# A change to a kernel

A Trainium2 kernel in raw Bass. Each change is traced through the code before it is run; then its result is given, and at the end why.

## The reference

~~~python
import numpy as np
import jax
import jax.numpy as jnp
def _softmax(x, axis=-1):
    return jax.nn.softmax(x, axis=axis)
def _gelu(x):
    return jax.nn.gelu(x, approximate=True)
def _silu(x):
    return jax.nn.silu(x)
def _sigmoid(x):
    return jax.nn.sigmoid(x)
def _layernorm(x, axis=-1, eps=1e-05):
    m = jnp.mean(x, axis=axis, keepdims=True)
    v = jnp.var(x, axis=axis, keepdims=True)
    return (x - m) / jnp.sqrt(v + eps)
def _scatter_add(tgt, idx, src, axis=0):
    return tgt.at[idx].add(src)
def _segment_sum(src, seg, n):
    return jax.ops.segment_sum(src, seg, n)
kernel_name = 'mk_adj_resnorm_d1_adj_r2_5ab0a3'
def setup_inputs(seed: int=0):
    np.random.seed(seed)
    _w = jnp.asarray
    def _rec_inputs():
        import jax
        import jax.numpy as jnp
        _gk = jax.random.key(seed)
        x = -0.0002928 + 1 * jax.random.normal(jax.random.fold_in(_gk, 1), (8192, 256), jnp.float32)
        _a = jax.random.bernoulli(jax.random.fold_in(_gk, 2), 0.00195312, (8192, 8192))
        _a = jnp.logical_or(_a, jnp.swapaxes(_a, -1, -2))
        _a = jnp.logical_or(_a, jnp.eye(8192, dtype=bool))
        _af = _a.astype(jnp.float32)
        _af = _af * jax.random.uniform(jax.random.fold_in(_gk, 3), (8192, 8192), jnp.float32, 0.05, 1)
        adj = _af
        return (x, adj)
    x, adj = _rec_inputs()
    def _L0_gnn_setup():
        import jax, jax.numpy as jnp
        import numpy as np
        EPS = 1e-08
        key = jax.random.key(seed)
        k1, k2, k3, k4 = jax.random.split(key, 4)
        N, IN, OUT = (4096, 256, 256)
        x = jax.random.normal(k1, (N, IN), dtype=jnp.float32)
        adj = jax.random.uniform(k2, (N, N), dtype=jnp.float32)
        W = jax.random.normal(k3, (OUT, IN), dtype=jnp.float32) * (1.0 / np.sqrt(IN))
        b = jax.random.normal(k4, (OUT,), dtype=jnp.float32) * 0.01
        return {'x': x, 'adj': adj, 'W': W, 'b': b}
    _L0_gnn_all = _L0_gnn_setup()
    _L0_gnn_in = {k: v for k, v in _L0_gnn_all.items() if k in ('W', 'b')}
    del _L0_gnn_all
    return {'x': x, 'adj': adj, 'L0_gnn_W': _L0_gnn_in['W'], 'L0_gnn_b': _L0_gnn_in['b']}
def reference(x, adj, L0_gnn_W, L0_gnn_b):
    import jax
    import jax.numpy as jnp
    def _L0_gnn_ref(x, adj, W, b):
        import jax, jax.numpy as jnp
        import numpy as np
        EPS = 1e-08
        deg = adj.sum(axis=1)
        dis = (deg + EPS) ** (-0.5)
        a_norm = dis[:, None] * adj * dis[None, :]
        h = a_norm @ x
        return h @ W.T + b
    x = _layernorm(x + _L0_gnn_ref(x, adj, L0_gnn_W, L0_gnn_b), axis=-1)
    return x
_drawn_inputs = setup_inputs
def setup_inputs(seed=0):
    import zlib
    import numpy as np
    out = dict(_drawn_inputs(seed))
    spreads = {}
    factors = {'L0_gnn_b': 6.272}
    for name, (base, spread) in spreads.items():
        noise = np.random.default_rng([zlib.crc32(name.encode()), seed]).standard_normal(out[name].shape)
        drawn = base * np.exp(spread * noise) if base else spread * noise
        out[name] = jnp.asarray(drawn.astype(out[name].dtype))
    for name, factor in factors.items():
        out[name] = (out[name] * factor).astype(out[name].dtype)
    return out
~~~

## The kernel

This version passes the check below. Lines that stand in the diff are not repeated here, as marked.

~~~python
import concourse.bass as bass
from concourse import mybir
from concourse.alu_op_type import AluOpType as ALU
from contextlib import ExitStack
F32 = mybir.dt.float32
F32R = mybir.dt.float32r
ACT = mybir.ActivationFunctionType
AX_X = mybir.AxisListType.X
P = 128
N = 8192
D = 256
Q = 32
PANELS = N // P
TILES = 8
CHUNKS = PANELS // TILES
GROUPS = CHUNKS
CW = TILES * P
QUARTERS = 4
QW = N // QUARTERS
QT = QW // P
ROWGROUPS = P // Q
RING = 3
DEG_EPS = 1e-8
# ... lines 24 to 42 stand in the diff
    ctx = ExitStack()
    with ctx:
        def sb(name, shape, dt=F32):
            return ctx.enter_context(nc.sbuf_tensor(name, shape, dt))
        def sem(name):
            return ctx.enter_context(nc.semaphore(name))
        raw = sb("raw", [P, QUARTERS, QW])
        tr = sb("tr", [P, 2, CW])
        hi = sb("hi", [P, RING, CW], F32R)
        lo = sb("lo", [P, RING, CW], F32R)
        y = sb("y", [P, PANELS, 2 * D], F32R)
        wt_sb = sb("wt_sb", [P, 2, D])
        xt_sb = sb("xt_sb", [P, 2, P])
        bias_sb = sb("bias_sb", [P, D])
        same_row = sb("same_row", [P, Q])
        minus_half = sb("minus_half", [P, 1])
        ones = sb("ones", [P, 1])
        sums = sb("sums", [P, 2, QUARTERS, ROWGROUPS])
        row_sum = sb("row_sum", [P, ROWGROUPS])
        spread = sb("spread", [P, ROWGROUPS, Q])
# ... lines 63 to 70 stand in the diff
        var_eps = sb("var_eps", [P, 1])
        rstd = sb("rstd", [P, 1])
        prod = ctx.enter_context(nc.psum_tensor("prod", [P, 2, 2 * D], F32))
        y_ps = ctx.enter_context(nc.psum_tensor("y_ps", [P, 2 * D], F32))
# ... lines 75 to 81 stand in the diff
        consts_made = sem("consts_made")
        summed = [sem(f"summed{k}") for k in range(QUARTERS)]
        transposed = sem("transposed")
        hi_done = sem("hi_done")
        lo_done = sem("lo_done")
        chunk_used = sem("chunk_used")
        row_sum_done = sem("row_sum_done")
        spread_done = sem("spread_done")
        fold_done = sem("fold_done")
        deg_done = sem("deg_done")
        dis_done = sem("dis_done")
        y_ps_done = sem("y_ps_done")
        y_hi_done = sem("y_hi_done")
        y_done = sem("y_done")
        half_read = sem("half_read")
        prod_read = sem("prod_read")
        spill_out = sem("spill_out")
        res_done = sem("res_done")
        z_done = sem("z_done")
        stats_done = sem("stats_done")
        mean_var_done = sem("mean_var_done")
        var_done = sem("var_done")
        rstd_done = sem("rstd_done")
        out_done = sem("out_done")
        out_stored = sem("out_stored")
        block = ctx.enter_context(nc.Block())
        def wait_apart(eng, semaphore, count):
            eng.compute_val(count)
# ... lines 110 to 124 stand in the diff
                sp.dma_start(raw[:, k, :], adj_rows[p, k, :, :]).then_inc(rows_in[k], 16)
            def wait_quarter_used(g, p, q, k):
                wait_apart(sp, summed[k], p + 1)
                if g > 2 * k:
                    wait_apart(sp, transposed, rows_base(g) + q * g + min(g, 2 * k + 2))
            for k in range(QUARTERS):
                load_quarter(0, k)
            for g in range(GROUPS):
                last = g == GROUPS - 1
                with sp.Fori(0, TILES - 1 if last else TILES) as q:
                    p = g * TILES + q
# ... lines 136 to 155 stand in the diff
            pool.dma_start(bias_sb[:, :], bias).then_inc(const_in, 16)
            pool.dma_start(xt_sb[:, :, :], x_t[0, :, :, :]).then_inc(xt_in, 16)
            pool.memset(minus_half[:, :], -0.5).then_inc(consts_made, 1)
            pool.memset(ones[:, :], 1.0).then_inc(consts_made, 1)
            pool.memset(same_row[:, :], 0.0).then_inc(consts_made, 1)
            for a in range(ROWGROUPS):
                pool.wait_ge(consts_made, 3 + a)
                pool.affine_select(out=same_row[:, :], in_=same_row[:, :], compare_op=ALU.not_equal, fill=1.0,
                                   base=-Q * a, pattern=[[-1, Q]], channel_multiplier=1).then_inc(consts_made, 1)
            def powers(p):
                wait_apart(pool, deg_done, p + 1)
                pool.tensor_tensor(dis[:, bass.ds(p, 1)], deg_col[:, :], minus_half[:, :], ALU.pow)\
                    .then_inc(dis_done, 1)
            def store_partial(p):
                pool.wait_ge(prod_read, p - TILES + 1)
                pool.dma_start(partial[p, :, :], spill[:, :]).then_inc(spill_out, 16)
            def load_xt(p):
                pool.wait_ge(y_ps_done, p)
                pool.dma_start(xt_sb[:, :, :], x_t[p, :, :, :]).then_inc(xt_in, 16)
            with pool.Fori(1, TILES + 1) as p:
                powers(p - 1)
                load_xt(p)
            with pool.Fori(TILES + 1, PANELS) as p:
                powers(p - 1)
                load_xt(p)
# ... lines 181 to 230 stand in the diff
            def y_high(p):
                act.wait_ge(dis_done, p + 1)
                act.wait_ge(y_ps_done, p + 1)
                act.activation(y[:, p, 0:D], y_ps[:, 0:D], ACT.Copy, scale=dis[:, bass.ds(p, 1)])\
# ... lines 235 to 268 stand in the diff
            def transpose(g, n0, c):
                split = n0 + c - 1 if c >= 2 else n0
                if not isinstance(split, int) or split > 0:
                    dve.wait_ge(lo_done, split)
                k, h = c // 2, c % 2 * TILES
                blocks = raw[:, k, :].rearrange("p (r t c) -> p t r c", r=ROWGROUPS, c=Q)[:, h:h + TILES]
                dve.transpose(tr[:, c % 2, :].rearrange("p (t r c) -> p t r c", t=TILES, c=Q), blocks)\
                    .then_inc(transposed, 1)
            def low_part(src, n, slot):
# ... lines 278 to 286 stand in the diff
                dve.tensor_reduce(row_sum[:, :], sums[:, p % 2, :, :].rearrange("p k r -> p r k"), AX_X, ALU.add)\
                    .then_inc(row_sum_done, 1)
                dve.wait_ge(row_sum_done, p + 1)
                if not isinstance(p, int) or p > 0:
                    dve.wait_ge(fold_done, p)
                dve.tensor_tensor(spread[:, :, :], same_row[:, None, :].to_broadcast([P, ROWGROUPS, Q]),
                                  row_sum[:, :, None].to_broadcast([P, ROWGROUPS, Q]), ALU.mult)\
                    .then_inc(spread_done, 1)
            def degrees(p):
                dve.wait_ge(fold_done, p + 1)
                if not isinstance(p, int) or p > 0:
                    dve.wait_ge(dis_done, p)
                dve.tensor_scalar(deg_col[:, :], deg_ps[:, 0:1], DEG_EPS, None, ALU.add).then_inc(deg_done, 1)
            def y_low(p):
                dve.wait_ge(y_hi_done, p + 1)
                dve.scalar_tensor_tensor(out=y[:, p, D:2 * D], in0=y_ps[:, 0:D], scalar=dis[:, bass.ds(p, 1)],
                                         in1=y[:, p, 0:D].bitcast(F32), op0=ALU.mult, op1=ALU.subtract)\
                    .then_inc(y_done, 1)
            def save_partial(p, chunks):
                m = p - TILES
                dve.wait_ge(chunk_used, chunks)
                if not isinstance(m, int) or m > 0:
                    dve.wait_ge(spill_out, 16 * m)
                dve.tensor_copy(spill[:, :], prod[:, p % 2, D:2 * D]).then_inc(half_read, 1)
                dve.wait_ge(half_read, m + 1)
# ... lines 312 to 395 stand in the diff
                pe.wait_ge(spread_done, p + 1)
                if not isinstance(p, int) or p > 0:
                    pe.wait_ge(deg_done, p)
                pe.matmul(deg_ps[:, 0:1], spread[:, :, :].rearrange("p r c -> p (r c)"), ones[:, :],
                          start=True, stop=True).then_inc(fold_done, 1)
            def x_w(p):
                pe.wait_ge(xt_in, 16 * (p + 1))
                if not isinstance(p, int) or p > 0:
                    pe.wait_ge(y_done, p)
                for h in range(2):
                    ins = pe.matmul(y_ps[:, 0:D], xt_sb[:, h, :], wt_sb[:, h, :], start=h == 0, stop=h == 1)
                ins.then_inc(y_ps_done, 1)
            def multiply(bank, n, slot, c, first, last):
                pe.wait_ge(lo_done, n + 1)
                for t in range(TILES):
                    tile = c * TILES + t
                    cols = slice(t * P, (t + 1) * P)
                    def by_high(stop):
                        return pe.matmul(prod[:, bank, :], hi[:, slot, cols], y[:, tile, :],
                                         start=first and t == 0, stop=stop)
                    def by_low():
                        return pe.matmul(prod[:, bank, D:2 * D], lo[:, slot, cols], y[:, tile, 0:D],
                                         start=False, stop=False)
                    if t < TILES - 1:
                        by_high(False)
                        by_low()
                    else:
                        by_low()
# ... lines 424 to 465 stand in the diff
    from concourse import mybir as _mybir
    from concourse.bass_utils import run_bass_kernel_spmd as _run
    x, adj, w, b = (_np.asarray(a) for a in (x, adj, L0_gnn_W, L0_gnn_b))
    arrays = {
        "adj_rows": _np.ascontiguousarray(
            adj.reshape(PANELS, ROWGROUPS, Q, QUARTERS, QT, ROWGROUPS, Q).transpose(0, 3, 5, 2, 1, 4, 6)
        ).reshape(PANELS, QUARTERS, P, QW),
        "adj_cols": _np.ascontiguousarray(
            adj.reshape(PANELS, P, CHUNKS, TILES, P).transpose(0, 2, 4, 3, 1)
        ).reshape(PANELS, CHUNKS, P, CW),
        "x": _np.ascontiguousarray(x),
        "x_t": _np.ascontiguousarray(x.reshape(PANELS, P, 2, P).transpose(0, 3, 2, 1)),
        "w_t": _np.ascontiguousarray(w.reshape(D, 2, P).transpose(2, 1, 0)),
        "bias": _np.ascontiguousarray(_np.broadcast_to(b, (P, D))),
    }
    nc = _bacc.Bacc("TRN2", target_bir_lowering=False, num_devices=1)
    f32 = _mybir.dt.float32
    ins = {k: nc.dram_tensor(k, a.shape, f32, kind="ExternalInput").ap() for k, a in arrays.items()}
    out = nc.dram_tensor("out", (N, D), f32, kind="ExternalOutput").ap()
    partial = nc.dram_tensor("partial", (PANELS, P, D), f32).ap()
    gnn_kernel(nc, out=out, partial=partial, **ins)
    r = _run(nc, [arrays], core_ids=[0])
    return r.results[0]["out"]
~~~

## The check

Each version is built for the chip and then run in the instruction-level simulator with its race detector on. The run must end, and the outputs must be finite and agree with the reference within bounds. A version can fail by a data race, a semaphore race, a deadlock, NaN or inf, wrong values, a read of memory that it has not written, or a refusal by the build. The simulator fills memory that was never written with NaN and refuses most reads of bytes that still belong to an earlier tile.

## Change 1, to the kernel above

~~~diff
--- before.py
+++ after.py
@@ -24,19 +24,28 @@
 NORM_EPS = 1e-5
 FIRST_CHUNKS = TILES * sum(range(GROUPS))
 FIRST_PANELS = PANELS - TILES
-LOOKBACK = 8
-def dve_sums(g):
-    return (0, 2) if g <= 2 else (0,)
+TURN = CHUNKS + 1
+FOLD_AFTER = 0
+SPREAD_AFTER, SAVE_AFTER, DEGREES_AFTER, Y_AFTER = 0, 1, 3, 5
 def rows_base(g):
     return TILES * sum(range(g))
-def cols_unroll(g):
-    return {4: 2, 5: 2, 6: 4, 7: 8}.get(g, 1)
 def cols_base(g):
-    return FIRST_CHUNKS + TILES * sum(CHUNKS - k for k in range(g))
-def back(t, turn):
-    same = [s for s in range(turn) if s % RING == t % RING]
-    earlier = [s for s in same if s < t]
-    return min(RING, t - earlier[-1] if earlier else t + turn - same[-1])
+    return FIRST_CHUNKS + TILES * TURN * g
+def ring_slot(t, period):
+    return 1 if period > 1 and period % RING == 1 and t == period - 1 else t % RING
+def ring_distances():
+    periods = [("rows", g, g) for g in range(1, GROUPS)] + [("cols", g, TURN) for g in range(GROUPS // 2)]
+    used, n, found = {}, 0, {}
+    for sweep, g, period in periods:
+        least = [RING] * period
+        for _ in range(TILES):
+            for t in range(period):
+                slot = ring_slot(t, period)
+                least[t] = min(least[t], n - used.get(slot, -RING))
+                used[slot] = n
+                n += 1
+        found[sweep, g] = least
+    return found
 def gnn_kernel(nc, adj_rows, adj_cols, x, x_t, w_t, bias, out, partial):
     x_panels = x.rearrange("(n p) d -> n p d", p=P)
     out_panels = out.rearrange("(n p) d -> n p d", p=P)
@@ -63,8 +72,9 @@
         deg_col = sb("deg_col", [P, 1])
         dis = sb("dis", [P, PANELS])
         spill = sb("spill", [P, D])
-        res = sb("res", [P, 2, D])
-        part = sb("part", [P, 2, D])
+        raw_more = sb("raw_more", [P, CW])
+        res = tr[:, 0, :].rearrange("p (i j d) -> p i j d", i=2, j=2)
+        part = tr[:, 1, :].rearrange("p (i j d) -> p i j d", i=2, j=2)
         z = sb("z", [P, 2, D])
         stats = sb("stats", [P, 6])
         mean_var = sb("mean_var", [P, 2])
@@ -75,7 +85,7 @@
         deg_ps = ctx.enter_context(nc.psum_tensor("deg_ps", [P, 2 * D], F32))
         unused = ctx.enter_context(nc.psum_tensor("unused", [P, ROWGROUPS, QW // ROWGROUPS], F32))
         rows_in = [sem(f"rows_in{k}") for k in range(QUARTERS)]
-        cols_in = [sem(f"cols_in{k}") for k in range(LOOKBACK)]
+        cols_in = [sem(f"cols_in{k}") for k in range(TURN)]
         const_in = sem("const_in")
         xt_in = sem("xt_in")
         res_in = sem("res_in")
@@ -110,15 +120,14 @@
             eng.wait_ge(consts_made, 3 + ROWGROUPS)
             eng.wait_ge(semaphore, count)
         def raw_chunk(slot):
-            return raw[:, slot // 2, slot % 2 * CW:(slot % 2 + 1) * CW]
-        def cols_slot(g, t):
-            turns = [(TILES // cols_unroll(k), cols_unroll(k) * (CHUNKS - k)) for k in range(g)]
-            slot = (sum(chunks for _, chunks in turns) + t) % LOOKBACK
-            loads = start = 0
-            for n, chunks in turns:
-                loads += n * sum((start + s) % LOOKBACK == slot for s in range(chunks))
-                start += chunks
-            return slot, loads
+            return raw[:, slot // 2, slot % 2 * CW:(slot % 2 + 1) * CW] if slot < CHUNKS else raw_more[:, :]
+        distances = ring_distances()
+        def turn_chunk(g, t):
+            return (0, g + t) if t < CHUNKS - g else (1, t - 1)
+        def turn_panels(g, i):
+            return g * TILES + i, (GROUPS - 1 - g) * TILES + i
+        def res_loads(g, i):
+            return (3 * TILES if g > 0 else 0) + max(g - 1, 0) * 4 * TILES + (4 if g > 0 else 3) * (i + 1)
         @block.sync
         def _(sp):
             def load_quarter(p, k):
@@ -136,20 +145,37 @@
                     for k in range(QUARTERS):
                         wait_quarter_used(g, p, q, k)
                         load_quarter(p + 1, k)
-            def load_chunk(p, c, slot):
-                sp.dma_start(raw_chunk(slot), adj_cols[p, c, :, :]).then_inc(cols_in[slot], 16)
-            for c in range(CHUNKS):
-                if c % 2 == 0:
-                    wait_quarter_used(GROUPS - 1, PANELS - 1, TILES - 1, c // 2)
-                load_chunk(0, c, cols_slot(0, c)[0])
-            for g in range(GROUPS):
-                unroll, per_panel = cols_unroll(g), CHUNKS - g
-                turn = unroll * per_panel
-                with sp.Fori(1 if g == 0 else 0, TILES // unroll) as i:
-                    for t in range(turn):
-                        wait_apart(sp, lo_done, cols_base(g) + i * turn + t + 1 - turn)
-                        load_chunk(g * TILES + i * unroll + t // per_panel, g + t % per_panel,
-                                   cols_slot(g, t)[0])
+            def load_chunk(g, i, t):
+                j, c = turn_chunk(g, t)
+                sp.dma_start(raw_chunk(t), adj_cols[turn_panels(g, i)[j], c, :, :]).then_inc(cols_in[t], 16)
+            def load_res(g, i):
+                turn = g * TILES + i
+                if not isinstance(turn, int) or turn > 0:
+                    wait_apart(sp, res_in, 16 * res_loads(g, i - 1))
+                if not isinstance(turn, int) or turn > 1:
+                    wait_apart(sp, z_done, 2 * turn - 2)
+                for j, p in enumerate(turn_panels(g, i)):
+                    sp.dma_start(res[:, i % 2, j, :], x_panels[p, :, :]).then_inc(res_in, 16)
+                    if g > 0 or j > 0:
+                        sp.dma_start(part[:, i % 2, j, :], partial[p, :, :]).then_inc(res_in, 16)
+            load_chunk(0, 0, TURN - 1)
+            for t in range(CHUNKS):
+                if t % 2 == 0:
+                    wait_quarter_used(GROUPS - 1, PANELS - 1, TILES - 1, t // 2)
+                load_chunk(0, 0, t)
+            sp.wait_ge(lo_done, FIRST_CHUNKS)
+            sp.wait_ge(spill_out, 16 * FIRST_PANELS)
+            load_res(0, 0)
+            def load_turn(g, i):
+                for t in range(TURN):
+                    wait_apart(sp, lo_done, cols_base(g) + (i - 1) * TURN + t + 1)
+                    load_chunk(g, i, t)
+                    if t == 2:
+                        load_res(g, i)
+            load_turn(0, 1)
+            for g in range(GROUPS // 2):
+                with sp.Fori(2 if g == 0 else 0, TILES) as i:
+                    load_turn(g, i)
         @block.gpsimd
         def _(pool):
             pool.dma_start(wt_sb[:, :, :], w_t).then_inc(const_in, 16)
@@ -181,50 +207,37 @@
                 store_partial(p - 1)
             powers(PANELS - 1)
             store_partial(PANELS - 1)
-            pool.wait_ge(spill_out, 16 * FIRST_PANELS)
-            def load_res(p, with_partial):
-                pool.dma_start(res[:, p % 2, :], x_panels[p, :, :]).then_inc(res_in, 16)
-                pool.dma_start(part[:, p % 2, :], partial[p if with_partial else TILES, :, :])\
-                    .then_inc(res_in, 16)
-            def add_bias(p):
-                wait_apart(pool, res_in, 32 * (p + 1))
-                pool.tensor_tensor(res[:, p % 2, :], res[:, p % 2, :], bias_sb[:, :], ALU.add)\
-                    .then_inc(res_done, 1)
-            def finish(p):
-                pool.wait_ge(var_done, p + 1)
-                pool.tensor_tensor(rstd[:, :], var_eps[:, :], minus_half[:, :], ALU.pow).then_inc(rstd_done, 1)
-                pool.wait_ge(out_done, p + 1)
-                pool.dma_start(out_panels[p, :, :], z[:, p % 2, :]).then_inc(out_stored, 16)
-            load_res(0, False)
-            add_bias(0)
-            load_res(1, False)
-            add_bias(1)
-            with pool.Fori(0, TILES - 2) as p:
-                finish(p)
-                load_res(p + 2, False)
-                add_bias(p + 2)
-            with pool.Fori(TILES - 2, PANELS - 2) as p:
-                finish(p)
-                load_res(p + 2, True)
-                add_bias(p + 2)
-            finish(PANELS - 2)
-            finish(PANELS - 1)
+            def add_bias(g, i):
+                wait_apart(pool, res_in, 16 * res_loads(g, i))
+                for j in range(2):
+                    pool.tensor_tensor(res[:, i % 2, j, :], res[:, i % 2, j, :], bias_sb[:, :], ALU.add)\
+                        .then_inc(res_done, 1)
+            def finish(g, i):
+                for j, p in enumerate(turn_panels(g, i)):
+                    done = 2 * (g * TILES + i) + j + 1
+                    pool.wait_ge(var_done, done)
+                    pool.tensor_tensor(rstd[:, :], var_eps[:, :], minus_half[:, :], ALU.pow).then_inc(rstd_done, 1)
+                    pool.wait_ge(out_done, done)
+                    pool.dma_start(out_panels[p, :, :], z[:, j, :]).then_inc(out_stored, 16)
+            for g in range(GROUPS // 2):
+                with pool.Fori(0, TILES) as i:
+                    add_bias(g, i)
+                    finish(g, i)
             pool.wait_ge(out_stored, 16 * PANELS)
         @block.scalar
         def _(act):
-            def sum_quarter(g, p, k):
+            def sum_quarter(p, k):
                 act.wait_ge(rows_in[k], 16 * (p + 1))
-                before = [j for j in range(k) if j not in dve_sums(g)]
-                if before:
-                    act.wait_ge(summed[before[-1]], p + 1)
+                if k > 0:
+                    act.wait_ge(summed[k - 1], p + 1)
                 elif not isinstance(p, int) or p > 0:
                     act.wait_ge(summed[QUARTERS - 1], p)
                 for r in range(ROWGROUPS):
                     ins = act.activation(unused[:, r, :], raw[:, k, r * QW // ROWGROUPS:(r + 1) * QW // ROWGROUPS],
                                          ACT.Copy, accum_out=sums[:, p % 2, k, r:r + 1])
                 ins.then_inc(summed[k], 1)
-            def high_part(src, n, slot, t, turn):
-                used = n - back(t, turn) + 1
+            def high_part(src, n, slot, distance):
+                used = n - distance + 1
                 if not isinstance(used, int) or used > 0:
                     act.wait_ge(chunk_used, used)
                 act.activation(hi[:, slot, :], src, ACT.Copy).then_inc(hi_done, 1)
@@ -235,34 +248,28 @@
                     .then_inc(y_hi_done, 1)
             def rows_panel(g, q):
                 p, n0 = g * TILES + q, rows_base(g) + q * g
+                if not isinstance(p, int) or p > 1:
+                    act.wait_ge(row_sum_done, p - 1)
                 for k in range(QUARTERS):
-                    if k not in dve_sums(g):
-                        if not isinstance(p, int) or p > 1:
-                            act.wait_ge(row_sum_done, p - 1)
-                        sum_quarter(g, p, k)
+                    sum_quarter(p, k)
                     for c in range(2 * k, min(g, 2 * k + 2)):
                         act.wait_ge(transposed, n0 + c + 1)
-                        high_part(tr[:, c % 2, :], n0 + c, (ring_start + c) % RING, c, g)
-                    if k == 1 and (not isinstance(p, int) or p > 0):
+                        high_part(tr[:, c % 2, :], n0 + c, ring_slot(c, g), distances["rows", g][c])
+                    if k == 2 and (not isinstance(p, int) or p > 0):
                         y_high(p - 1)
-            ring_start = 0
             for g in range(GROUPS):
                 peeled = {0: 2, 1: 1}.get(g, 0)
                 for q in range(peeled):
                     rows_panel(g, q)
                 with act.Fori(peeled, TILES) as q:
                     rows_panel(g, q)
-                ring_start = (ring_start + g) % RING
             y_high(PANELS - 1)
-            for g in range(GROUPS):
-                unroll, per_panel = cols_unroll(g), CHUNKS - g
-                turn = unroll * per_panel
-                with act.Fori(0, TILES // unroll) as i:
-                    for t in range(turn):
-                        slot, loads = cols_slot(g, t)
-                        act.wait_ge(cols_in[slot], 16 * (loads + i + 1))
-                        high_part(raw_chunk(slot), cols_base(g) + i * turn + t, (ring_start + t) % RING, t, turn)
-                ring_start = (ring_start + turn) % RING
+            for g in range(GROUPS // 2):
+                with act.Fori(0, TILES) as i:
+                    for t in range(TURN):
+                        act.wait_ge(cols_in[t], 16 * (g * TILES + i + 1))
+                        high_part(raw_chunk(t), cols_base(g) + i * TURN + t, ring_slot(t, TURN),
+                                  distances["cols", g][t])
         @block.vector
         def _(dve):
             dve.wait_ge(consts_made, 3 + ROWGROUPS)
@@ -278,9 +285,6 @@
                 dve.wait_ge(hi_done, n + 1)
                 dve.tensor_tensor(lo[:, slot, :], src, hi[:, slot, :].bitcast(F32), ALU.subtract)\
                     .then_inc(lo_done, 1)
-            def sum_quarter(p, k):
-                dve.tensor_reduce(sums[:, p % 2, k, :], raw[:, k, :].rearrange("p (r c) -> p r c", r=ROWGROUPS),
-                                  AX_X, ALU.add).then_inc(summed[k], 1)
             def spread_sums(p):
                 for k in range(QUARTERS):
                     dve.wait_ge(summed[k], p + 1)
@@ -312,84 +316,85 @@
                 dve.tensor_tensor(spill[:, :], prod[:, p % 2, 0:D], spill[:, :], ALU.add).then_inc(prod_read, 1)
             def rows_panel(g, q, with_last, with_partial):
                 p, n0 = g * TILES + q, rows_base(g) + q * g
-                if with_last:
-                    spread_sums(p - 1)
-                for k in range(QUARTERS):
-                    dve.wait_ge(rows_in[k], 16 * (p + 1))
-                    for c in range(2 * k, min(g, 2 * k + 2)):
-                        transpose(g, n0, c)
-                        if c >= 1:
-                            low_part(tr[:, (c - 1) % 2, :], n0 + c - 1, (ring_start + c - 1) % RING)
-                    if k in dve_sums(g):
-                        sum_quarter(p, k)
-                    if k == 0 and with_last:
+                def next_transpose(c):
+                    if c % 2 == 0:
+                        dve.wait_ge(rows_in[c // 2], 16 * (p + 1))
+                    transpose(g, n0, c)
+                if g > 0:
+                    next_transpose(0)
+                for c in range(max(g, 1)):
+                    last = c >= g - 1
+                    if c + 1 < g:
+                        next_transpose(c + 1)
+                    if g > 0:
+                        low_part(tr[:, c % 2, :], n0 + c, ring_slot(c, g))
+                    if with_last and c == SPREAD_AFTER:
+                        spread_sums(p - 1)
+                    if with_partial and (c == SAVE_AFTER or last and c < SAVE_AFTER):
+                        save_partial(p - 1, n0)
+                    if with_last and (c == DEGREES_AFTER or last and c < DEGREES_AFTER):
                         degrees(p - 1)
-                if g > 0:
-                    low_part(tr[:, (g - 1) % 2, :], n0 + g - 1, (ring_start + g - 1) % RING)
-                if with_last:
-                    y_low(p - 1)
-                if with_partial:
-                    save_partial(p - 1, n0)
-            ring_start = 0
+                    if with_last and (c == Y_AFTER or last and c < Y_AFTER):
+                        y_low(p - 1)
             for g in range(GROUPS):
                 peeled = 2 if g <= 1 else 0
                 for q in range(peeled):
                     rows_panel(g, q, with_last=g + q > 0, with_partial=g * q > 0)
                 with dve.Fori(peeled, TILES) as q:
                     rows_panel(g, q, with_last=True, with_partial=g > 0)
-                ring_start = (ring_start + g) % RING
             spread_sums(PANELS - 1)
             degrees(PANELS - 1)
             y_low(PANELS - 1)
             save_partial(PANELS - 1, FIRST_CHUNKS)
-            def add_up(p, with_partial, chunks):
-                m = FIRST_PANELS + p
-                s = p % 2
+            def add_up(g, i, j):
+                p, seq = turn_panels(g, i)[j], 2 * (g * TILES + i) + j
+                m = FIRST_PANELS + seq
+                chunks = cols_base(g) + i * TURN + (CHUNKS - g if j == 0 else TURN)
+                ours = part[:, i % 2, j, :]
                 dve.wait_ge(chunk_used, chunks)
-                dve.wait_ge(res_done, p + 1)
-                if not isinstance(p, int) or p > 1:
-                    dve.wait_ge(out_stored, 16 * (p - 1))
-                if with_partial:
-                    dve.tensor_tensor(part[:, s, :], prod[:, s, D:2 * D], part[:, s, :], ALU.add)\
-                        .then_inc(half_read, 1)
+                dve.wait_ge(res_done, seq + 1)
+                if g > 0 or not isinstance(i, int) or i > 0:
+                    dve.wait_ge(out_stored, 16 * (seq - 1))
+                if g > 0 or j > 0:
+                    dve.tensor_tensor(ours, prod[:, j, D:2 * D], ours, ALU.add).then_inc(half_read, 1)
                 else:
-                    dve.tensor_copy(part[:, s, :], prod[:, s, D:2 * D]).then_inc(half_read, 1)
+                    dve.tensor_copy(ours, prod[:, j, D:2 * D]).then_inc(half_read, 1)
                 dve.wait_ge(half_read, m + 1)
-                dve.tensor_tensor(part[:, s, :], prod[:, s, 0:D], part[:, s, :], ALU.add).then_inc(prod_read, 1)
+                dve.tensor_tensor(ours, prod[:, j, 0:D], ours, ALU.add).then_inc(prod_read, 1)
                 dve.wait_ge(prod_read, m + 1)
-                dve.scalar_tensor_tensor(out=z[:, s, :], in0=part[:, s, :], scalar=dis[:, bass.ds(p, 1)],
-                                         in1=res[:, s, :], op0=ALU.mult, op1=ALU.add).then_inc(z_done, 1)
-                wait_apart(dve, z_done, p + 1)
-                dve.bn_stats(stats[:, :], z[:, s, :]).then_inc(stats_done, 1)
-                wait_apart(dve, stats_done, p + 1)
+                dve.scalar_tensor_tensor(out=z[:, j, :], in0=ours, scalar=dis[:, bass.ds(p, 1)],
+                                         in1=res[:, i % 2, j, :], op0=ALU.mult, op1=ALU.add).then_inc(z_done, 1)
+                wait_apart(dve, z_done, seq + 1)
+                dve.bn_stats(stats[:, :], z[:, j, :]).then_inc(stats_done, 1)
+                wait_apart(dve, stats_done, seq + 1)
                 dve.bn_aggr(mean_var[:, :], stats[:, :]).then_inc(mean_var_done, 1)
-                dve.wait_ge(mean_var_done, p + 1)
+                dve.wait_ge(mean_var_done, seq + 1)
                 dve.tensor_scalar(var_eps[:, :], mean_var[:, 1:2], NORM_EPS, None, ALU.add).then_inc(var_done, 1)
-            def normalise(p):
-                dve.wait_ge(rstd_done, p + 1)
-                s = p % 2
-                dve.tensor_scalar(z[:, s, :], z[:, s, :], mean_var[:, 0:1], rstd[:, :], ALU.subtract, ALU.mult)\
+            def normalise(g, i, j):
+                dve.wait_ge(rstd_done, 2 * (g * TILES + i) + j + 1)
+                dve.tensor_scalar(z[:, j, :], z[:, j, :], mean_var[:, 0:1], rstd[:, :], ALU.subtract, ALU.mult)\
                     .then_inc(out_done, 1)
-            def cols_turn(g, i, last):
-                unroll, per_panel = cols_unroll(g), CHUNKS - g
-                turn = unroll * per_panel
-                for t in range(turn):
-                    p, c = g * TILES + i * unroll + t // per_panel, t % per_panel
-                    low_part(raw_chunk(cols_slot(g, t)[0]), cols_base(g) + i * turn + t, (ring_start + t) % RING)
-                    there_is, with_partial = last if t < per_panel else (True, g > 0)
-                    if there_is and c == min(1, per_panel - 1):
-                        add_up(p - 1, with_partial, cols_base(g) + i * turn + t - c)
-                    if there_is and c == per_panel - 1:
-                        normalise(p - 1)
-            for g in range(GROUPS):
-                peeled = {0: 3, 1: 1}.get(g, 0)
-                for i in range(peeled):
-                    cols_turn(g, i, (g + i > 0, False))
-                with dve.Fori(peeled, TILES // cols_unroll(g)) as i:
-                    cols_turn(g, i, (True, g > 0))
-                ring_start = (ring_start + cols_unroll(g) * (CHUNKS - g)) % RING
-            add_up(PANELS - 1, True, cols_base(GROUPS))
-            normalise(PANELS - 1)
+            def cols_turn(g, i, with_last):
+                for t in range(TURN):
+                    low_part(raw_chunk(t), cols_base(g) + i * TURN + t, ring_slot(t, TURN))
+                    for j in range(2):
+                        end = CHUNKS - g if j == 0 else TURN
+                        for place, step in ((end + 1, add_up), (end + 2, normalise)):
+                            if place == t:
+                                step(g, i, j)
+                            elif place - TURN == t and with_last:
+                                step(g, i - 1, j)
+            for g in range(GROUPS // 2):
+                cols_turn(g, 0, False)
+                if g == 0:
+                    cols_turn(0, 1, True)
+                with dve.Fori(2 if g == 0 else 1, TILES) as i:
+                    cols_turn(g, i, True)
+                for j in range(2):
+                    end = CHUNKS - g if j == 0 else TURN
+                    for place, step in ((end + 1, add_up), (end + 2, normalise)):
+                        if place >= TURN:
+                            step(g, TILES - 1, j)
         @block.tensor
         def _(pe):
             def fold_sums(p):
@@ -424,42 +429,38 @@
                         by_high(last).then_inc(chunk_used, 1)
             def rows_panel(g, q, with_last):
                 p, n0 = g * TILES + q, rows_base(g) + q * g
-                if with_last:
+                m = p - TILES
+                if with_last and g <= 1:
                     fold_sums(p - 1)
                     x_w(p - 1)
-                if g == 0:
-                    return
-                m = p - TILES
-                if not isinstance(m, int) or m > 1:
+                if g > 0 and (not isinstance(m, int) or m > 1):
                     pe.wait_ge(prod_read, m - 1)
                 for c in range(g):
                     if c == g - 1:
                         pe.wait_ge(y_done, TILES * g)
-                    multiply(p % 2, n0 + c, (ring_start + c) % RING, c, c == 0, c == g - 1)
+                    multiply(p % 2, n0 + c, ring_slot(c, g), c, c == 0, c == g - 1)
+                    if g > 1 and c == FOLD_AFTER:
+                        fold_sums(p - 1)
+                        x_w(p - 1)
             pe.wait_ge(const_in, 32)
-            ring_start = 0
             for g in range(GROUPS):
                 peeled = 2 if g <= 1 else 0
                 for q in range(peeled):
                     rows_panel(g, q, with_last=g + q > 0)
                 with pe.Fori(peeled, TILES) as q:
                     rows_panel(g, q, with_last=True)
-                ring_start = (ring_start + g) % RING
             fold_sums(PANELS - 1)
             x_w(PANELS - 1)
-            for g in range(GROUPS):
-                unroll, per_panel = cols_unroll(g), CHUNKS - g
-                turn = unroll * per_panel
-                with pe.Fori(0, TILES // unroll) as i:
-                    for t in range(turn):
-                        p, c = g * TILES + i * unroll + t // per_panel, g + t % per_panel
-                        if c == g:
-                            pe.wait_ge(prod_read, FIRST_PANELS + p - 1)
+            for g in range(GROUPS // 2):
+                with pe.Fori(0, TILES) as i:
+                    for t in range(TURN):
+                        j, c = turn_chunk(g, t)
+                        if t in (0, CHUNKS - g):
+                            pe.wait_ge(prod_read, FIRST_PANELS + 2 * (g * TILES + i) + j - 1)
                         if c == CHUNKS - 1:
                             pe.wait_ge(y_done, PANELS)
-                        multiply(p % 2, cols_base(g) + i * turn + t, (ring_start + t) % RING, c,
-                                 c == g, c == CHUNKS - 1)
-                ring_start = (ring_start + turn) % RING
+                        multiply(j, cols_base(g) + i * TURN + t, ring_slot(t, TURN), c,
+                                 t in (0, CHUNKS - g), c == CHUNKS - 1)
 def kernel(x, adj, L0_gnn_W, L0_gnn_b):
     import numpy as _np
     import concourse.bacc as _bacc
~~~

### Trace

1. Hunks in order.
- Helpers: `TURN` = 9 replaces `LOOKBACK`; `ring_slot` and `ring_distances` replace `back` and `ring_start`.
- Buffers: `res` and `part` become views of `tr`; `raw_more` is added.
- Semaphores: `cols_in` grows from 8 to 9.
- SP: chunk loads go by turns, and SP takes over `load_res`.
- Pool: `add_bias` and `finish` go by turns of two panels.
- ACT: it sums all quarters, and `y_high` moves to `k == 2`.
- DVE: `rows_panel` is reordered; `add_up` and `normalise` sit at places in a turn.
- PE: `fold_sums`/`x_w` follow chunk 0 when g > 1; the columns use bank `j`.

2. Space. The old `res` and `part` took 2048 bytes each per partition; `raw_more` takes 1024 × 4 = 4096. The change is zero bytes, with one more semaphore.

3. Coverage. With g = 0, j = 0 has chunks 0..7 of panel i, and t = 8 gives j = 1, c = 7 of panel 56 + i. With g = 3, t = 0..4 gives c = 3..7 of panel 24 + i, and t = 5..8 gives c = 4..7 of panel 32 + i. The row sweep gave group G chunks 0..G-1, so every product occurs once. `t in (0, CHUNKS - g)` and `c == CHUNKS - 1` mark each group's ends.

4. Are `hi`/`lo` slots reused too early? For g = 1 the slot is always 0 and the least distance is 1, so `used` = n: the previous chunk is used. For g = 4 the slots are 0,1,2,1, with distance 2 at t = 1 and t = 3. For g = 7 they are 0,1,2,0,1,2,1, with distance 2 at t = 1 and t = 6. The first column turn has n = 225 in slot 1 against n = 223, and `least` holds 2. A distance capped at 3 waits for a later chunk than necessary, which is stricter. The simulated n equals `rows_base` and `cols_base` (224 + 72g). DVE's `lo` write follows `hi_done`, so it inherits the wait.

5. Row sweep on DVE at g = 7. The order is transpose 0; transpose 1, low 0, spread; transpose 2, low 1, save; then low 2; low 3, degrees; low 4; low 5, `y_low`; low 6. `transpose(c+1)` waits `lo_done` n0 + c, so low c-1, already issued, has freed that half of `tr`; ACT's read is covered through `hi_done`.

6. Could that order lock? `degrees(p-1)` waits `fold_done` p; PE folds after chunk 0 of panel p, which needs low 0 and `prod_read` m-1 from panel p-1's save. `x_w(p-1)` needs `y_done` p-1, given in panel p-1. ACT reaches `y_high(p-1)` after high 5, while degrees came after low 3. `y_low` follows low 5, so it asks nothing of high 6. Save waits `chunk_used` n0 and the store of p-2, which Pool issued in its earlier trip. No cycle. At g = 0 and g = 1 the clauses with `last` run every step at c = 0; PE folds first there. At panel 8 PE waits `y_done` 8, given by `y_low(7)`, which does not need that product.

7. ACT sums. `row_sum_done` p-1 frees half `p % 2` of `sums`; the chain `summed[k-1]`, then `summed[3]` for the next panel, orders rewrites of `unused`. SP reloads a quarter only after `summed[k]` and, where used, `transposed`.

8. Is `tr` still in use when `load_res(0, 0)` writes it? SP waits `lo_done` 224: all row low parts are complete, and each waited on its high part. `spill_out` 16 × 56 covers every `partial` row read. `part` of g = 0, j = 0 is not loaded, but `dve.tensor_copy(ours, ...)` writes it first.

9. `res_in`. Turn 0 adds 48, and turn i of g = 0 ends at 48(i+1). For g = 1, i = 0 the entry wait is 16 × 24, exactly the earlier total; g = 2 enters at 16 × 56. Thus no increment of a later turn can satisfy Pool's wait early. The DMAs of a turn share the semaphore, but only their full sum is awaited, which meets the Trainium skill's DMA rule that only a full count means landed. Reuse of slot `i % 2` waits `z_done` 2·turn - 2, exactly both panels of turn - 2, the last readers.

10. Raw chunks. Slot 8 is `raw_more`, untouched by rows. Slots 0..7 wait for their last quarter use at turn 0, then `lo_done` of the same t one turn back. `cols_in[t]` reaches 16(g·8+i+1), with one load in flight per semaphore.

11. Steps in a column turn. For g = 0, j = 0 adds up at t = 0 of the next turn and normalises at t = 1; then j = 1 adds up at t = 1 and normalises at t = 2. For g = 1, j = 0 adds up at t = 8 and normalises at the next t = 0. For g = 3 the places are 6 and 7. The tail runs places >= 9, so the last turn loses nothing. Sequence order holds, which `mean_var` and `rstd` need; Pool's next `rstd` write also follows `out_done`.

12. Banks. PE at t = 0 waits 56 + 2·turn - 1, so the former bank 0 result is read; at j = 1 it waits 56 + 2·turn, the former bank 1. At turn 0 these are 55 and 56, panels 62 and 63. DVE reads one bank while PE fills the other, so the collision rule on the Trainium skill's PSUM page is kept. `y_done` 64 is awaited at c = 7; tiles below 56 were covered in row group 7.

13. Column cycles? SP's `load_res(turn)` needs add-up of turn - 2, j = 1, which DVE does at t = 1 of turn - 1, before the low part SP already awaited at t = 2. Pool's `add_bias(i)` needs normalise j = 1 of turn i-1, at t = 2; the earliest add-up of turn i is at t = 6. For g = 0, ACT's high part at t = 1 needs chunk 8 of the previous turn, whose bank was freed a turn before. All advance.

14. `z[:, j]` reuse: does `out_stored` 16(seq-1) truly prove store seq-2? Store seq-1 may already be in flight on the same Pool queue, and the Trainium skill warns that mixed increments can fill such a count. The threshold, queue and overlap of two stores match the earlier version's `16 * (p - 1)`, which the check accepted; the change opens no wider overlap, though this remains the weakest wait.

15. Weighing. No slot, bank, count or order fault was found. The riskiest new access is SP's DMA into `tr` through `res`/`part`, closed by `sp.wait_ge(lo_done, FIRST_CHUNKS)` and later by the `z_done` wait. The forecast is a pass, with the shared `out_stored` count as residual doubt.

Verdict before the run: it passes the check (chance of passing: 83 in 100).

### Result

The version failed with a semaphore race.

~~~text
SemaphoreRace: DVE (I-6841) waits for semaphore $143 out_stored >= 16, which can be met by Pool (I-1206) (incremented it to 16) and also by Pool (I-1218) (incremented it to 32): on hardware the wait may pass after either.
~~~

## Trying a fix

Step 14 names it: at `seq` 2, DVE's `out_stored` >= 16 (I-6841) counts Pool's store 0 (I-1206, to 16), while store 1 (I-1218, to 32) may already be in flight. One semaphore per `z[:, j]` half makes each awaited count exact.

~~~diff
--- before.py
+++ after.py
@@ -114,5 +114,5 @@
         rstd_done = sem("rstd_done")
         out_done = sem("out_done")
-        out_stored = sem("out_stored")
+        out_stored = [sem(f"out_stored{j}") for j in range(2)]
         block = ctx.enter_context(nc.Block())
         def wait_apart(eng, semaphore, count):
@@ -219,10 +219,11 @@
                     pool.tensor_tensor(rstd[:, :], var_eps[:, :], minus_half[:, :], ALU.pow).then_inc(rstd_done, 1)
                     pool.wait_ge(out_done, done)
-                    pool.dma_start(out_panels[p, :, :], z[:, j, :]).then_inc(out_stored, 16)
+                    pool.dma_start(out_panels[p, :, :], z[:, j, :]).then_inc(out_stored[j], 16)
             for g in range(GROUPS // 2):
                 with pool.Fori(0, TILES) as i:
                     add_bias(g, i)
                     finish(g, i)
-            pool.wait_ge(out_stored, 16 * PANELS)
+            for j in range(2):
+                pool.wait_ge(out_stored[j], 16 * (PANELS // 2))
         @block.scalar
         def _(act):
@@ -355,5 +356,5 @@
                 dve.wait_ge(res_done, seq + 1)
                 if g > 0 or not isinstance(i, int) or i > 0:
-                    dve.wait_ge(out_stored, 16 * (seq - 1))
+                    dve.wait_ge(out_stored[j], 16 * (g * TILES + i))
                 if g > 0 or j > 0:
                     dve.tensor_tensor(ours, prod[:, j, D:2 * D], ours, ALU.add).then_inc(half_read, 1)
~~~

Before turn T rewrites `z[:, j]`, exactly T stores of that half have been issued, and the next one needs `out_done` from DVE after this wait, so no uncounted increment can meet it. The final waits of 512 each cover 32 stores. One more semaphore is needed and no more SBUF. `res_in`, `spill_out` and `cols_in` recount cleanly; a second fault hidden behind the first in the column turns is the main doubt. Chance of passing: 85 in 100.

The patched version passed the check.

The run confirms that the patched version passes the simulator's check; it was not run on a chip. The patch cures the fault: each DVE wait on `out_stored[j]` names the full count of the stores of that half already issued. It adds no further order and gives up nothing, since the stores of the two halves may still overlap. The printed lines show no other place to mend. The split final waits were not tested alone.

## Why change 1 failed

The rule follows from the message and the Trainium skill's DMA page: an increment that a wait does not count, but that could fill its count in place of one that it counts, must be ordered after that wait or after the increments that it counts. Here store 1's increments are ordered after neither the wait for 16 nor store 0's increments. Before the change, Pool waited for a full `res_in` count between two stores, which likely kept them apart.

A chip could be harmed: eight engines finished with both stores make up the count while another still reads `z[:, 0, :]`, which DVE then overwrites (not run).

The trace in hindsight. Step 14 asked the right question and closed it wrongly: "The threshold, queue and overlap of two stores match the earlier version's `16 * (p - 1)`, which the check accepted; the change opens no wider overlap". The Pool program between the stores was not compared.

Formerly `finish(p)` was followed by `load_res(p + 2, ...)` on the same Pool queue and by `add_bias(p + 2)`, which waited `32 * (p + 3)` on `res_in` before the next `finish`. By the DMA page's strongly ordered increment, that full count puts store p's writes, its increments of `out_stored` among them, before store p + 1 is issued; likely this is what the checker credited. The diff moves `load_res` to SP and puts both stores in one `for j` loop, where the waits between them say nothing of the first store's completion. Step 15 then kept "No slot, bank, count or order fault was found" despite that doubt. The patched version leaves the turns, slots and banks of steps 3, 4, 11 and 12 as they were, and it passed.

To carry over. When DMAs are moved to another queue, check whether waiting for them was what kept two other DMAs on one semaphore from being in flight together, and list what the issuing engine still waits for between those two.
